# A change to a kernel

A Trainium2 kernel in raw Bass. Each change is traced through the code before it is run; then its result is given, and at the end why.

## The inputs

The reference program's inputs, by name, type and shape:

~~~text
x: float32 [32, 64, 128]
ctx_768: float32 [32, 64, 96]
L0_xattn_Wq: float32 [128, 1024]
L0_xattn_Wk: float32 [96, 1024]
L0_xattn_Wv: float32 [96, 1024]
L0_xattn_Wo: float32 [1024, 128]
L0_xattn_bo: float32 [128]
L0_ffn_Wg: float32 [128, 16]
L0_ffn_bg: float32 [16]
L0_ffn_W1: float32 [16, 128, 512]
L0_ffn_b1: float32 [16, 512]
L0_ffn_W2: float32 [16, 512, 128]
L0_ffn_b2: float32 [16, 128]
L1_xattn_Wq: float32 [128, 128]
L1_xattn_Wk: float32 [128, 96]
L1_xattn_Wv: float32 [128, 96]
L1_xattn_Wo: float32 [128, 128]
L1_xattn_bo: float32 [128]
L1_ffn_Wqkv: float32 [6, 128, 3072]
L1_ffn_q_scale: float32 [6, 64]
L1_ffn_k_scale: float32 [6, 64]
L1_ffn_Wo: float32 [6, 1024, 128]
L1_ffn_ln_g: float32 [6, 128]
L1_ffn_ln_b: float32 [6, 128]
L1_ffn_W1: float32 [6, 128, 682]
L1_ffn_b1: float32 [6, 682]
L1_ffn_W2: float32 [6, 341, 128]
L1_ffn_b2: float32 [6, 128]
~~~

## The kernel

This version passes the check below. Parts that the changes do not touch are left out, as marked.

~~~python
from contextlib import ExitStack
import numpy as np
import concourse.bass as bass
from concourse import mybir
F32 = mybir.dt.float32
BF16 = mybir.dt.bfloat16
I32 = mybir.dt.int32
ALU = mybir.AluOpType
ACT = mybir.ActivationFunctionType
AX_X = mybir.AxisListType.X
P = 128
D = 128
BATCH, SEQ = 32, 64
TILES = BATCH * SEQ // P
CTX_D = 96
HEADS, HEAD_D = 16, 64
INNER = HEADS * HEAD_D
PAIRS = HEADS // 2
XHEADS, XHEAD_D = 4, 32
EXPERTS, HIDDEN = 16, 512
CAP = BATCH * SEQ // EXPERTS
SLOTS = EXPERTS * CAP
DEPTH = 6
WINDOW = 32
FF = D * 4 * 2 // 3
FF_CHUNKS = 3
# ... lines 27 to 31 left out
C_IDENT, C_SHIFT, C_TRI, C_ONES, C_MASK = 0, 128, 256, 384, 512
C_ROPE, C_EXPERT, C_END = 1024, 1280, 1296
B_MOE1, B_FF1, B_LNG, B_LNB, B_END = 0, 64, 100, 106, 112
# ... lines 35 to 38 left out
class Queue:
    def __init__(self, counts):
        self.steps, self.waited, self.counts = [], {}, counts
    def wait(self, *marks):
        for m in marks:
            if isinstance(m, (list, tuple)):
                self.wait(*m)
            elif m is not None and self.waited.get(m.sem, 0) < m.value:
                self.waited[m.sem] = m.value
                self.steps.append((None, m.sem, m.value))
    def do(self, instruction, sem=None, by=1):
        self.steps.append((instruction, sem, by))
        if sem is None:
            return None
        self.counts[sem] = self.counts.get(sem, 0) + by
        return Mark(sem, self.counts[sem])
# ... lines 55 to 62 left out
class Ring:
    def __init__(self, buffers):
        self.buffers, self.free, self.turn = buffers, [[] for _ in buffers], -1
    def take(self):
        self.turn = (self.turn + 1) % len(self.buffers)
        free, self.free[self.turn] = self.free[self.turn], None
        assert free is not None, "a buffer is taken before its last use is written down"
        return self.turn, self.buffers[self.turn], free
    def done(self, n, *marks):
        self.free[n] = list(marks)
def build(nc, t, out):
    counts = {}
    pe, act, dve, pool, sp = (Queue(counts) for _ in range(5))
    ctx = ExitStack()
    with ctx:
        def sb(name, shape, dt=F32):
            return ctx.enter_context(nc.sbuf_tensor(name, shape, dt))
        x = sb("x", [P, TILES, D])
        x_in = sb("x_in", [P, TILES, D])
        ctx_t = sb("ctx_t", [CTX_D, BATCH * SEQ])
        const = sb("const", [P, C_END])
        cols = sb("cols", [P, B_END])
        rows = sb("rows", [1, R_END])
        scales = sb("scales", [P, 2, DEPTH, HEAD_D])
        rope = sb("rope", [P, DEPTH, 4, HEAD_D])
        mask_b = sb("mask_b", [P, 512], BF16)
        ident_b = sb("ident_b", [P, P], BF16)
        tri_b = sb("tri_b", [P, P], BF16)
        ones_b = sb("ones_b", [P, P], BF16)
        w_in = [sb(f"w_in{n}", [P, 3 * INNER]) for n in range(2)]
        w_out = [sb(f"w_out{n}", [P, PAIRS, D]) for n in range(2)]
        w_ff1 = [sb(f"w_ff1{n}", [P, 2 * FF_CHUNKS, P]) for n in range(2)]
        w_ff2 = [sb(f"w_ff2{n}", [P, FF_CHUNKS, D]) for n in range(2)]
        wx = sb("wx", [P, 4, D])
# ... lines 97 to 103 stand in the diff
        r_sq = ring("sq", 2, [P, INNER])
        r_cos = ring("cos", 4, [P, INNER])
        r_sin = ring("sin", 2, [P, INNER])
        r_norm = ring("norm", 2, [P, 3, 2, HEADS])
        wide_rings = {
            "q": ring("qt", 1, [P, PAIRS, P]), "k": ring("kt", 1, [P, PAIRS, P]), "v": ring("v", 4, [P, INNER]),
            "p": ring("p", 2, [P, INNER]), "pt": ring("pt", 1, [P, INNER]), "ot": ring("ot", 1, [P, PAIRS, P])}
        narrow_rings = {
            "q": ring("xqt", 2, [P, 1, P]), "k": ring("xkt", 2, [P, 1, P]), "v": ring("xv", 3, [P, D]),
            "p": ring("xp", 2, [P, 2 * P]), "pt": ring("xpt", 1, [P, 2 * P]), "ot": ring("xot", 1, [P, 1, P])}
        rings_of = {"A": wide_rings, "L": wide_rings, "X": narrow_rings}
        r_soft = ring("soft", 5, [P, 3 * HEADS])
        r_ffx = ring("ffx", 1, [P, GROUP * P])
        r_gate = ring("gate", 2, [P, GROUP * P])
        r_hid = ring("hid", 1, [P, FF_CHUNKS, GROUP * P])
        r_big = Ring([ctx.enter_context(nc.psum_tensor(f"big{i}", [P, 1024], F32)) for i in range(3)])
        r_small = Ring([ctx.enter_context(nc.psum_tensor(f"small{i}", [P, 512], F32)) for i in range(2)])
        ident = const[:, C_IDENT:C_IDENT + P]
        shift = const[:, C_SHIFT:C_SHIFT + P]
        ones_row = const[0:1, C_ONES:C_ONES + P]
        m_const = sp.do(lambda e: e.dma_start(const[:, :], t["const"]), "const_loaded", 16)
        x_loaded = []
        x_d = t["x"].rearrange("(t p) d -> p t d", p=P)
        for q in range(4):
            a, b = 4 * q, 4 * q + 4
            x_loaded += 4 * [sp.do(lambda e, a=a, b=b: e.dma_start(x[:, a:b, :], x_d[:, a:b, :]),
                                   f"x_loaded{q}", 16)]
        for n, name in enumerate(("wq", "wk", "wv")):
            k = D if n == 0 else CTX_D
            m_wa = sp.do(lambda e, n=n, k=k, name=name: e.dma_start(
                w_in[1][0:k, n * INNER:(n + 1) * INNER], t[name]), "first_weights", 16)
        m_wa = sp.do(lambda e: e.dma_start(
            w_out[1][:, :, :], t["wo"].rearrange("(j p) n -> p j n", p=P)), "first_weights", 16)
        m_ctx = sp.do(lambda e: e.dma_start(ctx_t[:, :], t["ctx_t"]), "context_loaded", 16)
        for dst, src in ((cols[:, :], t["cols"]), (rows[:, :], t["rows"]), (wx[:, :, :], t["wx"]),
                         (wg[:, :], t["wg"]), (scales[:, :, :, :], t["scales"].to_broadcast([P, 2, DEPTH, HEAD_D]))):
            m_param = sp.do(lambda e, dst=dst, src=src: e.dma_start(dst, src), "parameters_loaded", 16)
        layer_free = [[], []]
        layer_loaded = {}
        def load_layer(n):
            b = n % 2
            sp.wait(layer_free[b])
            sem = f"layer_weights{b}"
            sp.do(lambda e: e.dma_start(w_in[b][:, :], t["wqkv"][n]), sem, 16)
            sp.do(lambda e: e.dma_start(w_out[b][:, :, :], t["lwo"][n].rearrange("(j p) n -> p j n", p=P)), sem, 16)
            sp.do(lambda e: e.dma_start(w_ff1[b][:, :, :], t["ff1"][n]), sem, 16)
            layer_loaded[n] = sp.do(lambda e: e.dma_start(
# ... lines 151 to 153 left out
        for dst, at, n in ((mask_b, C_MASK, 512), (ident_b, C_IDENT, P), (tri_b, C_TRI, P), (ones_b, C_ONES, P)):
            m_bf = dve.do(lambda e, dst=dst, at=at, n=n: e.tensor_copy(dst[:, :], const[:, at:at + n]), "bf16_constants")
        pool.wait(m_const, m_param)
        for n in range(DEPTH):
            for s in range(2):
                base = const[:, C_ROPE + 2 * s * HEAD_D:C_ROPE + 2 * (s + 1) * HEAD_D]
                m_rope = pool.do(lambda e, n=n, s=s, base=base: e.tensor_tensor(
                    rope[:, n, 2 * s, :], base[:, 0:HEAD_D], scales[:, s, n, :], ALU.mult), "rope_tables")
                half = HEAD_D // 2
                for h in range(2):
                    m_rope = pool.do(lambda e, n=n, s=s, base=base, h=h: e.tensor_tensor(
                        rope[:, n, 2 * s + 1, h * half:(h + 1) * half],
                        base[:, HEAD_D + h * half:HEAD_D + (h + 1) * half],
                        scales[:, s, n, (1 - h) * half:(2 - h) * half], ALU.mult), "rope_tables")
        x_ready = list(x_loaded)
        x_read = [[] for _ in range(TILES)]
        exp_tables = lambda: act.do(lambda e: e.preload_act_table_set("natural_log_exp_and_others"))
        exp_tables()
        def norm_factors(src, mark):
            sn, st, sfree = r_stat.take()
            dve.wait(mark, sfree)
            m = dve.do(lambda e: e.bn_stats(st[:, 0:6], src), "norm_stats")
            dve.wait(m)
            m = dve.do(lambda e: e.bn_aggr(st[:, 6:8], st[:, 0:6]), "norm_stats")
            act.wait(m)
            m = act.do(lambda e: e.activation(st[:, 8:9], st[:, 7:8], ACT.Ln, bias=st[:, 9:10]), "log")
            act.wait(m)
            m = act.do(lambda e: e.activation(st[:, 8:9], st[:, 8:9], ACT.Exp, scale=-0.5), "inverse_root")
            return sn, st, m
        def layer_norm(src, factors, place=None):
            sn, st, m = factors
            n, xn, free = r_xn.take() if place is None else (None, None, None)
            dve.wait(m, free)
            dst = xn[:, :] if place is None else place
            m = dve.do(lambda e: e.tensor_scalar(dst, src, st[:, 6:7], st[:, 8:9], ALU.subtract, ALU.mult),
                       "normalized")
            r_stat.done(sn, m)
            return n, xn, m
        for st in r_stat.buffers:
            m_eps = dve.do(lambda e, st=st: e.memset(st[:, 9:10], LN_EPS), "epsilon")
        act.wait(m_eps)
        floor_shift = sb("floor_shift", [P, 1])
        m_fs = dve.do(lambda e: e.memset(floor_shift[:, :], 0.5 * LN_SHIFT * float(np.log(2.0))), "epsilon")
        act.wait(m_fs)
        def transposed(src, mark):
            ps_n, ps, ps_free = r_small.take()
            pe.wait(mark, ps_free, m_const)
            m_read = pe.do(lambda e: e.transpose(ps[:, 0:P], src, ident), "tile_turned")
            n, xt, free = r_xt.take()
            act.wait(m_read, free)
            m = act.do(lambda e: e.activation(xt[:, :], ps[:, 0:P], ACT.Copy), "tile_copied")
            r_small.done(ps_n, m)
            return n, xt, m, m_read
        def evacuate(ps_n, ps, width, ring_to, mark, sem):
            n, dst, free = ring_to.take()
            flat = dst[:, :] if len(dst.shape) == 2 else dst[:, :, :].rearrange("p a b -> p (a b)")
            act.wait(mark, free)
# ... lines 211 to 219 stand in the diff
            i = s["tile"]
            ps_n, ps, ps_free = r_small.take()
            pe.wait(x_ready[i], ps_free)
            pe.do(lambda e: e.matmul(ps[0:64, 0:P], x[:, i, 0:64], ident, start=True, stop=True))
            m = pe.do(lambda e: e.matmul(ps[64:128, 0:P], x[:, i, 64:128], shift, start=True, stop=True),
                      "shifted")
            x_read[i] = [m]
            n, xt, free = r_xt.take()
            act.wait(m, free)
            m = act.do(lambda e: e.activation(xt[:, :], ps[:, 0:P], ACT.Copy), "tile_copied")
            r_small.done(ps_n, m)
            s["xt_n"], s["xt"], s["xt_m"] = n, xt, m
        def project_cross(s, which):
            i, first = s["tile"], s["kind"] == "A"
            n_out = PAIRS if first else 1
            ps_n, ps, free = r_big.take()
            pe.wait(free, s["xt_m"], m_ctx, m_wa if first else m_param)
            if which == "q":
                rhs, k = s["xt"][:, :], D
            else:
                rhs, k = ctx_t[:, i * P:(i + 1) * P], CTX_D
            off = 0 if which == "q" else INNER
            for j in range(n_out):
                lhs = w_in[1][0:k, off + j * P:off + (j + 1) * P] if first else wx[0:k, 0 if which == "q" else 1, :]
                m = pe.do(lambda e, j=j, lhs=lhs: e.matmul(ps[:, j * P:(j + 1) * P], lhs, rhs, start=True, stop=True),
                          "cross_projected" if j == n_out - 1 else None)
            if which == "q":
                r_xt.done(s["xt_n"], m)
            s[which + "_n"], s[which], s[which + "_m"] = evacuate(
                ps_n, ps, n_out * P, rings_of[s["kind"]][which], m, which + "_ready")
        def project_cross_v(s):
            i, first = s["tile"], s["kind"] == "A"
            ps_n, ps, free = r_big.take()
            pe.wait(free, m_ctx, m_wa if first else m_param)
            lhs = ctx_t[:, i * P:(i + 1) * P]
            if first:
# ... lines 256 to 259 left out
            else:
                m = pe.do(lambda e: e.matmul(ps[:, 0:D], lhs, wx[0:CTX_D, 2, :], start=True, stop=True), "v_projected")
            s["v_n"], s["v"], s["v_m"] = evacuate(ps_n, ps, INNER if first else D, rings_of[s["kind"]]["v"], m, "v_ready")
        def project_layer(s, which):
            b, col = s["layer"] % 2, {"q": 0, "k": 1, "v": 2}[which]
            ps_n, ps, free = r_big.take()
            pe.wait(free, s["xt_m"], layer_loaded[s["layer"]])
            for c in range(2):
                at = col * INNER + c * 512
                m = pe.do(lambda e, c=c, at=at: e.matmul(ps[:, c * 512:(c + 1) * 512], s["xt"][:, :],
                                                         w_in[b][:, at:at + 512], start=True, stop=True),
                          "rows_projected" if c else None)
            if which == "v":
                r_xt.done(s["xt_n"], m)
                s["v_n"], s["v"], s["v_m"] = evacuate(ps_n, ps, INNER, wide_rings["v"], m, "v_ready")
                return
            s[which + "_raw"] = evacuate(ps_n, ps, INNER, r_raw, m, "rows_raw")
        def rotate(s, which):
# ... lines 278 to 281 left out
            table = rope[:, s["layer"], 2 * col, None, :].to_broadcast([P, HEADS, HEAD_D])
            sine = rope[:, s["layer"], 2 * col + 1, :].rearrange("p (s d) -> p s d", s=2)[:, None, :, :].to_broadcast(
                [P, HEADS, 2, HEAD_D // 2])
            c_n, cs, c_free = r_cos.take()
            s_n, sn, s_free = r_sin.take()
            dve.wait(raw_m, c_free, s_free, m_rope)
            m_cos = dve.do(lambda e: e.tensor_tensor(heads(cs[:, :]), heads(raw[:, :]), table, ALU.mult), "rotated")
            m_sin = dve.do(lambda e: e.tensor_tensor(halves(sn[:, :]), halves(raw[:, :])[:, :, ::-1, :], sine, ALU.mult),
                           "rotated")
            pool.wait(m_sin)
            m_add = pool.do(lambda e: e.tensor_tensor(cs[:, :], cs[:, :], sn[:, :], ALU.add), "rotation_added")
            r_sin.done(s_n, m_add)
            s[which + "_raw"] = (raw_n, raw, raw_m, m_sin)
            s[which + "_rows"] = [c_n, cs, m_add]
        def square(s, which):
            raw_n, raw, raw_m, m_sin = s[which + "_raw"]
            sq_n, sq, sq_free = r_sq.take()
            act.wait(raw_m, sq_free)
            m = act.do(lambda e: e.activation(sq[:, :], raw[:, :], ACT.Square), "squared")
            r_raw.done(raw_n, m_sin, m)
            s[which + "_sq"] = (sq_n, sq, m)
        def sum_squares(s, which):
# ... lines 304 to 309 left out
            s["norm_m"] = dve.do(lambda e: e.tensor_reduce(
                nm[:, 0, col, :], sq[:, :].rearrange("p (h d) -> p h d", d=HEAD_D), AX_X, ALU.add), "norm_summed")
            r_sq.done(sq_n, s["norm_m"])
        def inverse_norms(s):
# ... lines 314 to 320 left out
            s["norm_m"] = act.do(lambda e: e.activation(nm[:, 2, :, :], nm[:, 1, :, :], ACT.Exp,
                                                        bias=floor_shift[:, :], scale=-0.5), "inverse_root")
        def scale_rows(s, which):
            c_n, cs, m_add = s[which + "_rows"]
            n_n, nm, _ = s["norm"]
# ... lines 326 to 334 left out
        def turn(s, which):
            c_n, cs, m_rows = s[which + "_rows"]
            ps_n, ps, free = r_big.take()
# ... lines 338 to 344 left out
        def scores(s):
# ... lines 346 to 351 left out
            ps_n, ps, free = r_big.take()
            pe.wait(free, s["q_m"], s["k_m"])
            qt, kt = s["q"], s["k"]
            if masked:
                pe.wait(m_bf)
# ... lines 357 to 390 left out
        def exponentials(s):
# ... lines 392 to 395 left out
        def normalize(s):
            p_n, p, t_n, sm, m, width, groups, _ = s["soft"]
# ... lines 398 to 409 left out
        def turn_probabilities(s):
            p_n, p, width = s["soft"][0], s["soft"][1], s["soft"][5]
            rings = rings_of[s["kind"]]
            ps_n, ps, free = r_big.take()
# ... lines 414 to 419 left out
        def weigh(s):
# ... lines 421 to 423 left out
            ps_n, ps, free = r_big.take()
            pe.wait(free, s["pt_m"], s["v_m"])
            for n in range(pairs):
                for h in range(2):
                    for b in range(2):
                        j = n
                        head = 2 * j + h
                        lo, at = (h * hd, b * 512 + j * SEQ) if wide else (head * hd, b * 512)
# ... lines 432 to 448 left out
        def output(s):
            i, kind = s["tile"], s["kind"]
            o = s["o"]
            ps_n, ps, free = r_small.take()
            pe.wait(free, s["o_m"], m_const, m_param)
            if kind != "L":
                at = R_BO0 if kind == "A" else R_BO1
# ... lines 456 to 463 left out
            dve.wait(m, x_read[i], x_ready[i])
            x_ready[i] = dve.do(lambda e: e.tensor_tensor(x[:, i, :], x[:, i, :], ps[:, 0:D], ALU.add), "x_updated")
            r_small.done(ps_n, x_ready[i])
            if kind == "X":
                pool.wait(x_ready[i])
                m_kept = pool.do(lambda e: e.tensor_copy(x_in[:, i, :], x[:, i, :]), "x_kept")
                dve.wait(m_kept)
                x_ready[i] = layer_norm(x[:, i, :], norm_factors(x[:, i, :], x_ready[i]), place=x[:, i, :])[2]
            s["done"] = m
        def ff_input(s):
            i = s["tile"]
            ps_n, ps, free = r_small.take()
            pe.wait(x_ready[i], free)
# ... lines 477 to 482 left out
            r_small.done(ps_n, m1)
            s["xs"] = (n, xs, norm_factors(xs[:, :], m2))
        def ff_norm(s):
            n, xs, factors = s["xs"]
            xn_n, xn, m = layer_norm(xs[:, :], factors)
            r_xs.done(n, m)
            s["xn"] = (xn_n, xn, m)
        def ff_turn(s):
            xn_n, xn, m = s["xn"]
            layer, g, k = s["layer"], s["group"], s["tile"] % GROUP
            ps_n, ps, free = r_small.take()
            pe.wait(m, free)
            m = pe.do(lambda e: e.transpose(ps[:, 0:P], xn[:, :], ident), "tile_turned")
            r_xn.done(xn_n, m)
            if k == 0:
                g["fx_n"], g["fx"], g["fx_free"] = r_ffx.take()
            act.wait(m, g["fx_free"], m_param)
            fx = g["fx"]
            g["fx_m"] = act.do(lambda e: e.activation(
                fx[:, k * P:(k + 1) * P], ps[:, 0:P], ACT.Identity, bias=cols[:, B_LNB + layer:B_LNB + layer + 1],
                scale=cols[:, B_LNG + layer:B_LNG + layer + 1]), "tile_copied")
            r_small.done(ps_n, g["fx_m"])
        def ff_hidden(s):
# ... lines 506 to 509 left out
            g["h_n"], hid, h_free = r_hid.take()
            g["h"] = hid
            for c in range(FF_CHUNKS):
                ps_n, ps, free = r_big.take()
# ... lines 514 to 518 left out
                at = B_FF1 + 2 * FF_CHUNKS * layer + c
                g_n, gate, g_free = r_gate.take()
                act.wait(m, g_free)
                m_g = act.do(lambda e, ps=ps, at=at, gate=gate: e.activation(
                    gate[:, :], ps[:, 0:512], ACT.Gelu,
                    bias=cols[:, at + FF_CHUNKS:at + FF_CHUNKS + 1]), "gated")
                dve.wait(m_g, h_free)
                g["h_m"] = dve.do(lambda e, ps=ps, at=at, gate=gate, c=c: e.scalar_tensor_tensor(
                    out=hid[:, c, :], in0=ps[:, 512:1024], scalar=cols[:, at:at + 1], in1=gate[:, :],
                    op0=ALU.add, op1=ALU.mult), "hidden_ready")
                r_gate.done(g_n, g["h_m"])
                r_big.done(ps_n, g["h_m"])
            exp_tables()
            r_ffx.done(g["fx_n"], m)
        def ff_output(s):
            layer, i, g = s["layer"], s["tile"], s["group"]
            k, hid = i % GROUP, g["h"]
            ps_n, ps, free = r_small.take()
            pe.wait(free, g["h_m"])
            at = R_FF2 + layer * D
            pe.do(lambda e: e.matmul(ps[:, 0:D], ones_row, rows[:, at:at + D], start=True, stop=False))
            for c in range(FF_CHUNKS):
                m = pe.do(lambda e, c=c: e.matmul(ps[:, 0:D], hid[:, c, k * P:(k + 1) * P], w_ff2[layer % 2][:, c, :],
                                                  start=False, stop=(c == FF_CHUNKS - 1)),
                          "ff_projected" if c == FF_CHUNKS - 1 else None)
            dve.wait(m, x_read[i])
            x_ready[i] = dve.do(lambda e: e.tensor_tensor(x[:, i, :], x[:, i, :], ps[:, 0:D], ALU.add), "x_updated")
            r_small.done(ps_n, x_ready[i])
            if k == GROUP - 1:
                r_hid.done(g["h_n"], m)
            if i == TILES - 1 and layer + 2 < DEPTH:
                layer_free[layer % 2] = [m]
                load_layer(layer + 2)
            if layer == DEPTH - 1:
                pool.wait(x_ready[i])
                m = pool.do(lambda e: e.tensor_tensor(x_in[:, i, :], x_in[:, i, :], x[:, i, :], ALU.add),
                            "result_ready")
                sp.wait(m)
# ... lines 557 to 568 stand in the diff
        answers = t["answers"]
        m_z = pool.do(lambda e: e.memset(zeros, 0.0), "zeros")
        sp.wait(m_z)
        d_v = dispatched.rearrange("(h p s) d -> h p (s d)", h=2, p=P)
        for h in range(2):
            m_clear = sp.do(lambda e, h=h: e.dma_start(d_v[h], zeros), "dispatch_cleared", 16)
        m_zero_row = sp.do(lambda e: e.dma_start(answers[SLOTS:SLOTS + 1, :], zeros_buf[0:1, 0, 0:D]), "zero_row", 16)
        r_hid.done(zeros_n, m_clear, m_zero_row)
        expert_w = {}
        def load_expert(e_id):
            n1, both, free1 = r_cos.take()
            n2, b2, free2 = r_b2.take()
            w1, w2 = both[:, 0:HIDDEN], both[:, HIDDEN:].rearrange("p (c d) -> p c d", d=D)
            sp.wait(free1, free2)
            sem = f"expert_weights{n1}"
            sp.do(lambda e: e.dma_start(w1, t["mw1"][e_id]), sem, 16)
            sp.do(lambda e: e.dma_start(b2[:, :], t["mb2"][e_id:e_id + 1, :]), sem, 16)
            m = sp.do(lambda e: e.dma_start(w2, t["mw2"][e_id].rearrange("(c p) d -> p c d", p=P)), sem, 16)
# ... lines 587 to 732 stand in the diff
                    if 0 <= step - lag < len(items):
                        stage(items[step - lag])
        project = lambda which: lambda s: (project_layer if s["kind"] == "L" else project_cross)(s, which)
        turn_of = lambda which: lambda s: turn(s, which)
# ... lines 737 to 801 stand in the diff
        sems = {name: ctx.enter_context(nc.semaphore(name)) for name in counts}
        block = ctx.enter_context(nc.Block())
        @block.sync
        def _(e):
            sp.play(e, sems)
        @block.scalar
        def _(e):
            act.play(e, sems)
        @block.gpsimd
        def _(e):
            pool.play(e, sems)
        @block.vector
        def _(e):
            dve.play(e, sems)
        @block.tensor
        def _(e):
            pe.play(e, sems)
def shape_constants():
    f = np.float32
    c = np.zeros((P, C_END), f)
    tok = np.arange(P)
    c[:, C_IDENT:C_IDENT + P] = np.eye(P)
    c[:, C_SHIFT:C_SHIFT + P] = (tok[:, None] + 1 == tok[None, :]) & (tok[None, :] % SEQ != 0)
    c[:, C_TRI:C_TRI + P] = tok[:, None] < tok[None, :]
# ... lines 826 to 839 left out
    c[:, C_EXPERT:C_EXPERT + EXPERTS] = np.arange(EXPERTS)
    return c
def kernel(**inputs):
# ... lines 843 to 846 left out
    ff1 = np.zeros((DEPTH, D, 2, FF_CHUNKS * P), np.float32)
    ff1[:, :, :, :FF] = v["L1_ffn_W1"].reshape(DEPTH, D, 2, FF)
    ffb = np.zeros((DEPTH, 2, FF_CHUNKS * P), np.float32)
    ffb[:, :, :FF] = v["L1_ffn_b1"].reshape(DEPTH, 2, FF)
    ff2 = np.zeros((DEPTH, FF_CHUNKS * P, D), np.float32)
    ff2[:, :FF] = v["L1_ffn_W2"]
    cols = np.concatenate([
        v["L0_ffn_b1"].reshape(EXPERTS * HIDDEN // P, P).T,
# ... lines 855 to 857 left out
    wx = np.zeros((P, 4, D), np.float32)
# ... lines 859 to 861 left out
    arrays = {
        "const": shape_constants(),
        "x": v["x"].reshape(-1, D),
        "ctx_t": np.ascontiguousarray(v["ctx_768"].reshape(-1, CTX_D).T),
        "wq": v["L0_xattn_Wq"], "wk": v["L0_xattn_Wk"], "wv": v["L0_xattn_Wv"], "wo": v["L0_xattn_Wo"],
        "cols": np.ascontiguousarray(cols), "rows": np.ascontiguousarray(rows), "wx": wx,
        "wg": v["L0_ffn_Wg"],
        "scales": np.stack([v["L1_ffn_q_scale"], v["L1_ffn_k_scale"]])[None],
        "wqkv": v["L1_ffn_Wqkv"], "lwo": v["L1_ffn_Wo"],
        "ff1": ff1.reshape(DEPTH, D, chunks, P), "ff2": ff2,
# ... lines 872 to 874 left out
    t = {name: nc.dram_tensor(name + "_dram", a.shape, mybir.dt.from_np(a.dtype), kind="ExternalInput").ap()
         for name, a in arrays.items()}
    t["dispatched"] = nc.dram_tensor("dispatched", [SLOTS, D], F32, kind="Internal").ap()
    t["answers"] = nc.dram_tensor("answers", [SLOTS + 1, D], F32, kind="Internal").ap()
    out = nc.dram_tensor("out_dram", [BATCH * SEQ, D], F32, kind="ExternalOutput").ap()
    build(nc, t, out)
    r = run_bass_kernel_spmd(nc, [{name + "_dram": a for name, a in arrays.items()}], core_ids=[0])
    return r.results[0]["out_dram"].reshape(BATCH, SEQ, D)
~~~

## The check

Each version is built for the chip and then run in the instruction-level simulator with its race detector on. The run must end, and the outputs must be finite and agree with the reference within bounds. A version can fail by a data race, a semaphore race, a deadlock, NaN or inf, wrong values, a read of memory that it has not written, or a refusal by the build. The simulator fills memory that was never written with NaN and refuses most reads of bytes that still belong to an earlier tile.

## Change 1, to the kernel above

~~~diff
--- before.py
+++ after.py
@@ -97,7 +97,7 @@
         wg = sb("wg", [D, EXPERTS])
         def ring(name, n, shape, dt=F32):
             return Ring([sb(f"{name}{i}", shape, dt) for i in range(n)])
-        r_stat = ring("stat", 4, [P, 12])
+        r_stat = ring("stat", 8, [P, 12])
         r_xn = ring("xn", 4, [P, D])
         r_xt = ring("xt", 5, [P, P])
         r_raw = ring("raw", 2, [P, INNER])
@@ -211,9 +211,11 @@
             m = act.do(lambda e: e.activation(flat[:, 0:width], ps[:, 0:width], ACT.Copy), sem)
             r_big.done(ps_n, m)
             return n, dst, m
-        def input_cross(s):
+        def input_factors(s):
             i = s["tile"]
-            n, xn, m = layer_norm(x[:, i, :], norm_factors(x[:, i, :], x_ready[i]))
+            s["factors"] = norm_factors(x[:, i, :], x_ready[i])
+        def input_turn(s):
+            n, xn, m = layer_norm(x[:, s["tile"], :], s["factors"])
             s["xt_n"], s["xt"], s["xt_m"], m_read = transposed(xn[:, :], m)
             r_xn.done(n, m_read)
         def input_layer(s):
@@ -557,12 +559,12 @@
                 s["stored"] = sp.do(lambda e: e.dma_start(out[i * P:(i + 1) * P, :], x_in[:, i, :]), "stored", 16)
         r_xs = ring("xs", 2, [P, D])
         logits = sb("logits", [P, TILES, EXPERTS])
-        onehot = sb("onehot", [P, TILES, EXPERTS])
+        work = ring("route_work", 2, [P, EXPERTS])
         onehot_b = sb("onehot_b", [P, TILES, EXPERTS], BF16)
+        chosen_b = sb("chosen_b", [P, TILES, EXPERTS], BF16)
         top = sb("top", [P, 8, TILES])
         slot = sb("slot", [P, 2, TILES], I32)
         r_b2 = ring("moe_b2", 4, [1, D])
-        r_row = ring("moe_row", 2, [P, D])
         zeros_n, zeros_buf, _ = r_hid.take()
         zeros = zeros_buf[:, 0:2, :].rearrange("p a b -> p (a b)")
         dispatched = t["dispatched"]
@@ -587,146 +589,168 @@
             expert_w[e_id] = (n1, w1, w2, n2, b2, m)
         for e_id in range(4):
             load_expert(e_id)
-        raw_logits = sb("raw_logits", [P, TILES, EXPERTS])
-        def route_norm(s):
+        def route_factors(s):
             i = s["tile"]
-            s["kept"] = layer_norm(x[:, i, :], norm_factors(x[:, i, :], x_ready[i]), place=x_in[:, i, :])[2]
+            s["factors"] = norm_factors(x[:, i, :], x_ready[i])
+        def route_turn(s):
+            i = s["tile"]
+            s["kept"] = layer_norm(x[:, i, :], s["factors"], place=x_in[:, i, :])[2]
+            s["rt_n"], s["rt"], s["rt_m"], _ = transposed(x_in[:, i, :], s["kept"])
         def route_logits(s):
             i = s["tile"]
-            xt_n, xt, m_t, _ = transposed(x_in[:, i, :], s["kept"])
             ps_n, ps, free = r_small.take()
-            pe.wait(m_t, free, m_param)
-            pe.do(lambda e: e.matmul(ps[:, 0:EXPERTS], xt[:, :], wg[:, :], start=True, stop=False))
+            pe.wait(s["rt_m"], free, m_param)
+            pe.do(lambda e: e.matmul(ps[:, 0:EXPERTS], s["rt"][:, :], wg[:, :], start=True, stop=False))
             m = pe.do(lambda e: e.matmul(ps[:, 0:EXPERTS], ones_row, rows[:, R_BG:R_BG + EXPERTS],
                                          start=False, stop=True), "logits_ready")
-            r_xt.done(xt_n, m)
+            r_xt.done(s["rt_n"], m)
             dve.wait(m)
-            s["logits"] = dve.do(lambda e: e.tensor_copy(raw_logits[:, i, :], ps[:, 0:EXPERTS]), "logits_copied")
+            s["logits"] = dve.do(lambda e: e.tensor_copy(logits[:, i, :], ps[:, 0:EXPERTS]), "logits_copied")
             r_small.done(ps_n, s["logits"])
-        def routed(tiles):
-            lgv = raw_logits[:, :, :]
-            m_l = [s["logits"] for s in tiles]
-            kept = [s["kept"] for s in tiles]
-            def chain(fn, *marks):
-                dve.wait(*marks)
-                m = dve.do(fn, "routing")
-                dve.wait(m)
-                return m
+        def chain(fn, *marks):
+            dve.wait(*marks)
+            m = dve.do(fn, "routing")
+            dve.wait(m)
+            return m
+        def route_choice(s):
+            i = s["tile"]
+            expert = const[:, C_EXPERT:C_EXPERT + EXPERTS]
+            w_n, w, w_free = work.take()
+            chain(lambda e: e.tensor_reduce(top[:, 0, i:i + 1], logits[:, i, :], AX_X, ALU.max), s["logits"], w_free)
+            chain(lambda e: e.tensor_scalar(w[:, :], logits[:, i, :], top[:, 0, i:i + 1], -64.0, ALU.is_ge, ALU.mult))
+            chain(lambda e: e.tensor_tensor(w[:, :], w[:, :], expert, ALU.add))
+            chain(lambda e: e.tensor_reduce(top[:, 3, i:i + 1], w[:, :], AX_X, ALU.min))
+            chain(lambda e: e.tensor_scalar(top[:, 3, i:i + 1], top[:, 3, i:i + 1], 64.0, None, ALU.add))
+            m = chain(lambda e: e.tensor_scalar(onehot_b[:, i, :], expert, top[:, 3, i:i + 1], None, ALU.is_equal))
+            s["choice"] = m
+            if i + 1 < TILES:
+                m = chain(lambda e: e.tensor_tensor(chosen_b[:, i + 1, :], chosen_b[:, i, :], onehot_b[:, i, :],
+                                                    ALU.add))
+            work.done(w_n, m)
+        def route_count(s):
+            i = s["tile"]
+            s["count_n"], ps, free = r_small.take()
+            s["count"] = ps
+            pe.wait(s["choice"], free, m_bf)
+            pe.do(lambda e: e.matmul(ps[:, 0:EXPERTS], tri_b[:, :], onehot_b[:, i, :], start=True, stop=False))
+            s["count_m"] = pe.do(lambda e: e.matmul(ps[:, 0:EXPERTS], ones_b[:, :], chosen_b[:, i, :],
+                                                    start=False, stop=True), "earlier_counted")
+        def route_slot(s):
+            i = s["tile"]
+            ps = s["count"]
+            w_n, w, w_free = work.take()
+            m = chain(lambda e: e.tensor_tensor(w[:, :], ps[:, 0:EXPERTS], onehot_b[:, i, :], ALU.mult),
+                      s["count_m"], w_free)
+            r_small.done(s["count_n"], m)
+            m = chain(lambda e: e.tensor_reduce(top[:, 4, i:i + 1], w[:, :], AX_X, ALU.add))
+            work.done(w_n, m)
+            chain(lambda e: e.tensor_scalar(top[:, 5, i:i + 1], top[:, 3, i:i + 1], float(CAP),
+                                            top[:, 4, i:i + 1], ALU.mult, ALU.add))
+            chain(lambda e: e.tensor_scalar(top[:, 6, i:i + 1], top[:, 4, i:i + 1], float(CAP), float(2 * SLOTS),
+                                            ALU.is_ge, ALU.mult))
+            chain(lambda e: e.tensor_tensor(top[:, 5, i:i + 1], top[:, 5, i:i + 1], top[:, 6, i:i + 1], ALU.add))
+            m = chain(lambda e: e.tensor_copy(slot[:, 0, i:i + 1], top[:, 5, i:i + 1]))
+            pool.wait(m, m_clear, s["kept"])
+            s["dispatched"] = pool.do(lambda e: e.indirect_dma_start(
+                out=dispatched, out_offset=bass.IndirectOffsetOnAxis(ap=slot[:, 0, i:i + 1], axis=0),
+                in_=x_in[:, i, :], in_offset=None, bounds_check=SLOTS - 1, oob_is_err=False), "dispatched", 16)
+            chain(lambda e: e.tensor_scalar(top[:, 7, i:i + 1], top[:, 5, i:i + 1], float(SLOTS), None, ALU.min))
+            s["slot"] = chain(lambda e: e.tensor_copy(slot[:, 1, i:i + 1], top[:, 7, i:i + 1]))
+        m_chosen = dve.do(lambda e: e.memset(chosen_b[:, 0, :], 0.0), "epsilon")
+        dve.wait(m_chosen)
+        def gates(tiles):
             whole = [P, TILES, EXPERTS]
-            spread = lambda n: top[:, n, :, None].to_broadcast(whole)
-            expert = const[:, C_EXPERT:C_EXPERT + EXPERTS]
-            experts = expert[:, None, :].to_broadcast(whole)
-            chain(lambda e: e.tensor_reduce(top[:, 0, :], lgv, AX_X, ALU.max), m_l)
-            m = chain(lambda e: e.tensor_tensor(logits[:, :, :], lgv, spread(0), ALU.subtract))
+            m = chain(lambda e: e.tensor_tensor(logits[:, :, :], logits[:, :, :],
+                                                top[:, 0, :, None].to_broadcast(whole), ALU.subtract))
             act.wait(m)
-            m_e = act.do(lambda e: e.activation(onehot[:, :, :], logits[:, :, :], ACT.Exp), "gate_exponentials")
-            chain(lambda e: e.tensor_reduce(top[:, 1, :], onehot[:, :, :], AX_X, ALU.add), m_e)
+            m = act.do(lambda e: e.activation(logits[:, :, :], logits[:, :, :], ACT.Exp), "gate_exponentials")
+            chain(lambda e: e.tensor_reduce(top[:, 1, :], logits[:, :, :], AX_X, ALU.add), m)
             chain(lambda e: e.reciprocal(top[:, 2, :], top[:, 1, :]))
-            chain(lambda e: e.tensor_scalar(logits[:, :, :], logits[:, :, :], 0.0, -64.0, ALU.is_ge, ALU.mult))
-            chain(lambda e: e.tensor_tensor(logits[:, :, :], logits[:, :, :], experts, ALU.add))
-            chain(lambda e: e.tensor_reduce(top[:, 3, :], logits[:, :, :], AX_X, ALU.min))
-            chain(lambda e: e.tensor_scalar(top[:, 3, :], top[:, 3, :], 64.0, None, ALU.add))
-            chain(lambda e: e.tensor_tensor(onehot[:, :, :], experts, spread(3), ALU.is_equal))
-            m = chain(lambda e: e.tensor_copy(onehot_b[:, :, :], onehot[:, :, :]))
+        QUARTER = EXPERTS // 4
+        tokens, replies = [], []
+        by_expert = lambda ap: ap.rearrange("(e p) d -> p e d", p=P)
+        def load_tokens(tiles):
+            sp.wait([s["dispatched"] for s in tiles])
+            for h in range(2):
+                tokens.append(r_raw.take())
+                replies.append(r_sin.take())
+                for q in range(2):
+                    first = (2 * h + q) * QUARTER
+                    sp.wait(tokens[h][2])
+                    m = sp.do(lambda e, h=h, q=q, first=first: e.dma_start(
+                        tokens[h][1][:, q * QUARTER * D:(q + 1) * QUARTER * D].rearrange("p (e d) -> p e d", d=D),
+                        by_expert(dispatched[first * CAP:(first + QUARTER) * CAP, :])), f"tokens_loaded{2 * h + q}", 16)
+                    for s in experts[first:first + QUARTER]:
+                        s["tokens_m"] = m
+        def expert_turn(s):
+            h, k = divmod(s["expert"], EXPERTS // 2)
+            n, buf, _ = tokens[h]
+            s["xt_n"], s["xt"], s["xt_m"], m = transposed(buf[:, k * D:(k + 1) * D], s["tokens_m"])
+            if k == EXPERTS // 2 - 1:
+                r_raw.done(n, m)
+        def expert_hidden(s):
+            w1, xt = expert_w[s["expert"]][1], s["xt"]
+            ps_n, ps, free = r_big.take()
+            pe.wait(free, s["xt_m"], expert_w[s["expert"]][5])
+            for c in range(HIDDEN // P):
+                m = pe.do(lambda e, c=c: e.matmul(
+                    ps[:, c * P:(c + 1) * P], w1[:, c * P:(c + 1) * P], xt[:, :], start=True, stop=True),
+                    "expert_hidden" if c == HIDDEN // P - 1 else None)
+            r_xt.done(s["xt_n"], m)
+            s["h_n"], hb, h_free = r_sq.take()
+            s["h"] = hb
+            act.wait(m, h_free, m_param)
+            for c in range(HIDDEN // P):
+                at = B_MOE1 + s["expert"] * (HIDDEN // P) + c
+                m = act.do(lambda e, c=c, at=at: e.activation(
+                    hb[:, c * P:(c + 1) * P], ps[:, c * P:(c + 1) * P], ACT.Relu, bias=cols[:, at:at + 1]),
+                    "expert_relu")
+            r_big.done(ps_n, m)
+            s["h_m"] = m
+        def expert_output(s):
+            n1, _, w2, n2, b2, _ = expert_w[s["expert"]]
+            hb = s["h"]
             ps_n, ps, free = r_small.take()
-            pv = ps[:, 0:TILES * EXPERTS].rearrange("p (t e) -> p t e", e=EXPERTS)
-            pe.wait(m, free, m_bf)
-            pe.do(lambda e: e.matmul(pv, tri_b[:, :], onehot_b[:, :, :], start=True, stop=True))
-            for i in range(TILES - 1):
-                rest = TILES - 1 - i
-                m = pe.do(lambda e, i=i, rest=rest: e.matmul(
-                    pv[:, i + 1:, :], ones_b[:, :], onehot_b[:, i:i + 1, :].to_broadcast([P, rest, EXPERTS]),
-                    start=False, stop=True, skip_group_check=True), "earlier_counted" if rest == 1 else None)
-            chain(lambda e: e.tensor_tensor(logits[:, :, :], pv, onehot[:, :, :], ALU.mult), m)
-            m = chain(lambda e: e.tensor_reduce(top[:, 4, :], logits[:, :, :], AX_X, ALU.add))
+            pe.wait(free, s["h_m"])
+            pe.do(lambda e: e.matmul(ps[:, 0:D], ones_row, b2[:, :], start=True, stop=False))
+            for c in range(HIDDEN // P):
+                m = pe.do(lambda e, c=c: e.matmul(
+                    ps[:, 0:D], hb[:, c * P:(c + 1) * P], w2[:, c, :], start=False, stop=(c == HIDDEN // P - 1)),
+                    "expert_output" if c == HIDDEN // P - 1 else None)
+            r_b2.done(n2, m)
+            r_cos.done(n1, m)
+            r_sq.done(s["h_n"], m)
+            h, k = divmod(s["expert"], EXPERTS // 2)
+            n, y, y_free = replies[h]
+            dve.wait(m, y_free)
+            m = dve.do(lambda e: e.tensor_copy(y[:, k * D:(k + 1) * D], ps[:, 0:D]), "answer_copied")
             r_small.done(ps_n, m)
-            chain(lambda e: e.tensor_scalar(top[:, 5, :], top[:, 3, :], float(CAP), None, ALU.mult))
-            chain(lambda e: e.tensor_tensor(top[:, 5, :], top[:, 5, :], top[:, 4, :], ALU.add))
-            chain(lambda e: e.tensor_scalar(top[:, 6, :], top[:, 4, :], float(CAP), float(2 * SLOTS),
-                                            ALU.is_ge, ALU.mult))
-            chain(lambda e: e.tensor_tensor(top[:, 5, :], top[:, 5, :], top[:, 6, :], ALU.add))
-            chain(lambda e: e.tensor_copy(slot[:, 0, :], top[:, 5, :]))
-            chain(lambda e: e.tensor_scalar(top[:, 7, :], top[:, 5, :], float(SLOTS), None, ALU.min))
-            m = chain(lambda e: e.tensor_copy(slot[:, 1, :], top[:, 7, :]))
-            pool.wait(m, m_clear)
-            for i in range(TILES):
-                pool.wait(kept[i])
-                m_disp = pool.do(lambda e, i=i: e.indirect_dma_start(
-                    out=dispatched, out_offset=bass.IndirectOffsetOnAxis(ap=slot[:, 0, i:i + 1], axis=0),
-                    in_=x_in[:, i, :], in_offset=None, bounds_check=SLOTS - 1, oob_is_err=False), "dispatched", 16)
-            m_ans = []
-            sp.wait(m_disp)
-            rows_in = {}
-            def load_rows(e_id):
-                n, xr, free = r_row.take()
-                sp.wait(free)
-                rows_in[e_id] = (n, xr, sp.do(lambda e: e.dma_start(xr[:, :], dispatched[e_id * CAP:(e_id + 1) * CAP, :]),
-                                              f"slots_loaded{n}", 16))
-            load_rows(0)
-            for x_id in range(EXPERTS):
-                if x_id + 1 < EXPERTS:
-                    load_rows(x_id + 1)
-                n, xr, m = rows_in[x_id]
-                n1, w1, w2, n2, b2, m_w = expert_w[x_id]
-                xt_n, xt, m_t, m_read = transposed(xr[:, :], m)
-                r_row.done(n, m_read)
-                ps_n, ps, free = r_big.take()
-                pe.wait(free, m_t, m_w)
-                for c in range(HIDDEN // P):
-                    m = pe.do(lambda e, c=c, ps=ps, w1=w1, xt=xt: e.matmul(
-                        ps[:, c * P:(c + 1) * P], w1[:, c * P:(c + 1) * P], xt[:, :], start=True, stop=True),
-                        "expert_hidden" if c == HIDDEN // P - 1 else None)
-                r_xt.done(xt_n, m)
-                h_n, hb, h_free = r_sq.take()
-                act.wait(m, h_free)
-                for c in range(HIDDEN // P):
-                    at = B_MOE1 + x_id * (HIDDEN // P) + c
-                    m = act.do(lambda e, c=c, ps=ps, hb=hb, at=at: e.activation(
-                        hb[:, c * P:(c + 1) * P], ps[:, c * P:(c + 1) * P], ACT.Relu, bias=cols[:, at:at + 1]),
-                        "expert_relu")
-                r_big.done(ps_n, m)
-                ps_n, ps, free = r_small.take()
-                pe.wait(free, m)
-                pe.do(lambda e, ps=ps, b2=b2: e.matmul(ps[:, 0:D], ones_row, b2[:, :],
-                                                       start=True, stop=False))
-                for c in range(HIDDEN // P):
-                    m = pe.do(lambda e, c=c, ps=ps, hb=hb, w2=w2: e.matmul(
-                        ps[:, 0:D], hb[:, c * P:(c + 1) * P], w2[:, c, :], start=False, stop=(c == HIDDEN // P - 1)),
-                        "expert_output" if c == HIDDEN // P - 1 else None)
-                r_b2.done(n2, m)
-                r_cos.done(n1, m)
-                r_sq.done(h_n, m)
-                y_n, y, y_free = r_xn.take()
-                dve.wait(m, y_free)
-                m = dve.do(lambda e, y=y, ps=ps: e.tensor_copy(y[:, :], ps[:, 0:D]), "answer_copied")
-                r_small.done(ps_n, m)
+            if k % QUARTER == QUARTER - 1:
+                first, at = s["expert"] + 1 - QUARTER, (k + 1 - QUARTER) * D
                 act.wait(m)
-                m = act.do(lambda e, x_id=x_id, y=y: e.dma_start(answers[x_id * CAP:(x_id + 1) * CAP, :], y[:, :]),
-                           f"answer_stored{y_n}", 16)
-                r_xn.done(y_n, m)
-                m_ans.append(m)
-                if x_id + 4 < EXPERTS:
-                    load_expert(x_id + 4)
-            answered.extend(m_ans[-len(r_xn.buffers):])
+                m = act.do(lambda e: e.dma_start(
+                    by_expert(answers[first * CAP:(first + QUARTER) * CAP, :]),
+                    y[:, at:at + QUARTER * D].rearrange("p (e d) -> p e d", d=D)), "answers_stored", 16)
+                if k == EXPERTS // 2 - 1:
+                    r_sin.done(n, m)
+                answered.append(m)
+            if s["expert"] + 4 < EXPERTS:
+                load_expert(s["expert"] + 4)
         answered = []
-        def fetch_answer(s):
-            i = s["tile"]
-            n, y, free = r_back.take()
-            pool.wait(free, answered, m_zero_row)
-            m = pool.do(lambda e: e.indirect_dma_start(
-                out=y[:, :], out_offset=None, in_=answers,
-                in_offset=bass.IndirectOffsetOnAxis(ap=slot[:, 1, i:i + 1], axis=0),
-                bounds_check=SLOTS, oob_is_err=False), f"answer_fetched{n}", 16)
-            s["back"] = (n, y, m)
+        def fetch_answers(tiles):
+            pool.wait([s["dispatched"] for s in tiles], [s["slot"] for s in tiles], answered, m_zero_row)
+            for s in tiles:
+                i = s["tile"]
+                s["back"] = pool.do(lambda e, i=i: e.indirect_dma_start(
+                    out=x_in[:, i, :], out_offset=None, in_=answers,
+                    in_offset=bass.IndirectOffsetOnAxis(ap=slot[:, 1, i:i + 1], axis=0),
+                    bounds_check=SLOTS, oob_is_err=False), f"answer_fetched{i % 4}", 16)
         def add_answer(s):
             i = s["tile"]
-            n, y, m = s["back"]
-            dve.wait(m)
+            dve.wait(s["back"])
             x_ready[i] = dve.do(lambda e: e.scalar_tensor_tensor(
-                out=x[:, i, :], in0=y[:, :], scalar=top[:, 2, i:i + 1], in1=x[:, i, :],
+                out=x[:, i, :], in0=x_in[:, i, :], scalar=top[:, 2, i:i + 1], in1=x[:, i, :],
                 op0=ALU.mult, op1=ALU.add), "x_updated")
-            r_back.done(n, x_ready[i])
-        r_back = ring("back", 4, [P, D])
         def run(stages):
             for step in range(max(len(items) + lag for _, items, lag in stages)):
                 for stage, items, lag in stages:
@@ -737,65 +761,78 @@
         first = [{"kind": "A", "tile": i} for i in range(TILES)]
         run([
             (scores, first, 2),
+            (route_logits, first, 5),
             (turn_probabilities, first, 3),
-            (input_cross, first, 0),
             (project("k"), first, 1),
+            (route_choice, first, 5),
             (exponentials, first, 2),
+            (input_factors, first, 0),
             (weigh, first, 3),
             (project("q"), first, 1),
             (normalize, first, 2),
-            (route_norm, first, 4),
+            (route_factors, first, 4),
+            (project_cross_v, first, 1),
+            (route_count, first, 5),
             (output, first, 3),
-            (project_cross_v, first, 1),
-            (route_logits, first, 4),
+            (route_slot, first, 5),
+            (input_turn, first, 0),
+            (route_turn, first, 4),
         ])
-        routed(first)
         layer_free[1] = [first[-1]["done"]]
+        experts = [{"expert": n} for n in range(EXPERTS)]
+        load_tokens(first)
+        gates(first)
+        run([
+            (expert_turn, experts, 0),
+            (expert_hidden, experts, 1),
+            (expert_output, experts, 2),
+        ])
+        fetch_answers(first)
         load_layer(1)
-        second = [{"kind": "X", "tile": i} for i in range(TILES)]
+        second = [{"kind": "X", "tile": i, "back": first[i]["back"]} for i in range(TILES)]
         groups = [[{} for _ in range(TILES // GROUP)] for _ in range(DEPTH)]
         layers = [{"kind": "L", "layer": n, "tile": i, "group": groups[n][i // GROUP]}
                   for n in range(DEPTH) for i in range(TILES)]
-        start = 8
+        start = 6
         of = lambda stage, which: lambda s: stage(s, which)
         run([
-            (fetch_answer, second, 0),
-            (add_answer, second, 2),
-            (input_cross, second, 3),
             (scores, layers, start + 2),
             (turn_probabilities, layers, start + 3),
-            (scores, second, 5),
+            (add_answer, second, 0),
+            (input_factors, second, 0),
+            (scores, second, 3),
             (project("q"), layers, start),
             (ff_input, layers, start + 4),
             (exponentials, layers, start + 2),
-            (exponentials, second, 5),
+            (exponentials, second, 3),
             (of(rotate, "q"), layers, start),
-            (turn_probabilities, second, 6),
+            (turn_probabilities, second, 4),
             (project("k"), layers, start),
             (normalize, layers, start + 2),
-            (normalize, second, 5),
+            (normalize, second, 3),
             (of(rotate, "k"), layers, start),
             (ff_norm, layers, start + 4),
             (of(square, "q"), layers, start),
             (weigh, layers, start + 3),
             (ff_hidden, layers, start + 5),
-            (project_cross_v, second, 4),
-            (project("q"), second, 4),
-            (project("k"), second, 4),
+            (input_turn, second, 1),
+            (project("k"), second, 2),
+            (project_cross_v, second, 2),
+            (project("q"), second, 2),
             (project("v"), layers, start),
             (of(square, "k"), layers, start),
             (of(sum_squares, "q"), layers, start),
+            (ff_output, layers, start + 8),
             (turn_of("q"), layers, start + 1),
             (turn_of("k"), layers, start + 1),
-            (weigh, second, 6),
+            (weigh, second, 4),
             (of(sum_squares, "k"), layers, start),
             (inverse_norms, layers, start),
             (of(scale_rows, "q"), layers, start),
             (of(scale_rows, "k"), layers, start),
-            (ff_output, layers, start + 8),
             (ff_turn, layers, start + 4),
             (output, layers, start + 3),
-            (output, second, 6),
+            (output, second, 4),
             (input_layer, layers, start - 1),
         ])
         sp.wait(layers[-1]["stored"])
~~~

### Trace

1. Hunks, in order.
 - `r_stat` goes from 4 to 8 buffers.
 - `input_cross` splits into `input_factors` and `input_turn`.
 - `onehot`, `raw_logits`, `r_row` and `r_back` go. `work` (2 x [P,16]) and `chosen_b` (bf16) come.
 - Routing becomes per tile: `route_factors`, `route_turn`, `route_logits`, `route_choice`, `route_count`, `route_slot`. It touches `top`, `slot`, `r_small`, and semaphores `routing`, `earlier_counted`, `dispatched`.
 - `gates` is batched over `logits`.
 - `load_tokens` uses `r_raw` and `r_sin`, with semaphores `tokens_loaded0..3`.
 - Expert stages use `r_xt`, `r_big`, `r_sq`, `r_small`, and semaphore `answers_stored`.
 - `fetch_answers` gathers into `x_in`, on `answer_fetched{i % 4}`.
 - The schedules change and `start` becomes 6.

2. Space. Per partition, two 1024 B tensors, 1024 B of rows and 2048 B of `back` leave. 512 B of `chosen_b`, 128 B of `work` and 192 B of stats arrive. The total shrinks.

3. Is a `r_stat` buffer retaken before `done`? In a first-run step the takes are `input_factors(i)` and `route_factors(i-4)`, and both are closed by `input_turn` and `route_turn` in the same step. In the second run `input_factors` is held until the next step, with `ff_input` and `output` X takes between. That is at most a few of 8, and the epsilon column is set for every buffer by the loop over `r_stat.buffers`. Closed.

4. `r_small` has 2 buffers. `route_count` takes one and holds it until `route_slot`. Between them only `output` takes the other, and it calls `r_small.done`. No assert fires. In the PE queue the count waits on `s["choice"]`, produced by DVE instructions written earlier in the step, so there is no cycle.

5. Routing arithmetic. `chosen_b[:, 0, :]` is memset and DVE waits on it. Tile 0 writes `chosen_b[:, 1, :]`, tile 7 writes index 8, and tile 15 skips by `i + 1 < TILES`. Entries are at most 15, exact in bf16. The count is strict-lower within the tile plus the ones matmul over earlier tiles, `start=True` then `start=False` on the same 16 columns. PE's wait is on `choice(i)`. `chosen_b[i]` was written by an earlier `routing` increment in `route_choice(i-1)`, so the mark covers it. Slot = expert*128 + rank, plus 4096 for overflow; min with 2048 gives the zero row. The values agree with the old form.

6. `gates` subtracts the maximum in place, ACT writes `logits`, DVE sums after the wait, and the reciprocal fills `top[:, 2]`. `top[:, 0]` is not overwritten. Correct.

7. Experts. `load_tokens` takes both `r_raw` and both `r_sin` buffers, released at experts 7 and 15. The layers run only afterwards. `r_sq` is held by experts e and e-1 only, which is 2 buffers: `expert_hidden(e)` takes before `expert_output(e-1)` calls done, but e-2 was done a step earlier. `r_cos` buffers are returned before `load_expert(e+4)`. No deadlock appears.

8. `x_in` as gather destination: `fetch_answers` waits for all dispatches (which read `x_in`), and the slot chains follow the transposes and logits. `add_answer` reads `x_in` on DVE before the later `x_kept` copy, which waits on `x_ready`. No missing edge in the intended order. Whether the marks really prove completion is the next question.

9. Semaphore `answer_fetched0`. The loop is `for s in tiles:` with one `pool.do(... indirect_dma_start ...)` each, under a single wait before the loop. Tiles 0, 4, 8 and 12 all increment `answer_fetched0`, giving marks 16, 32, 48 and 64. The removed code waited on `free` of `r_back`, filled by `r_back.done(n, x_ready[i])`. Tile 4's fetch therefore could not be issued until tile 0's had landed and been used. The new code has no such wait, so all 16 gathers can be in flight.

10. What does `dve.wait(s["back"])` prove for tile 0? It waits for value 16. A DMA posts its 16 as up to 16 separate +1 increments from engines that finish independently. The Trainium skill's DMA page says two DMAs in flight sharing one semaphore can let the earlier wait pass on the later one's early completions. Twelve from tile 0 plus four from tile 4 meet 16 while parts of `x_in[:, 0, :]` are unwritten. Tile 4's wait for 32 has the same fault against tiles 8 and 12. Only tile 12's 64 is a full total. The same page says DMAs through one queue are not ordered in completion, so Pool's issue order does not close it.

11. `dispatched` now. Formerly only `sp.wait(m_disp)`, the total 256, was awaited. `sp.wait([s["dispatched"] for s in tiles])` adds one step per rising value: 16, 32, up to 256. Between two dispatches Pool waits on slot, `m_clear` and `kept`, none of which depends on the earlier dispatch landing. So the wait for 16 can be met by increments of tile 1's DMA. The last wait at 256 still orders the data, so this one harms no bytes, yet it is a wait that different increments can meet.

12. `answers_stored` has four ACT stores with marks 16, 32, 48, 64, and `pool.wait(... answered ...)` takes all in turn. No store waits for the previous one. `r_sin.done(n, m)` also records 32 for h=0, which stores of h=1 can help reach. The old per-buffer `answer_stored{y_n}` reissued only after its buffer was free.

13. `tokens_loaded{2 * h + q}` has one DMA per semaphore, and that is sound. `x_loaded{q}`, `first_weights` and `stored` are either one DMA each or awaited at the total in the printed lines.

14. Weighing. Arithmetic, rings, space and order of first writes hold. The fault is partial-total waits on semaphores shared by concurrent DMAs: met first at SP's wait for 16 on `dispatched`, then `answers_stored`, and with real data at risk on `answer_fetched0..3`. With the race detector on, a semaphore race is the expected report. The remaining doubt is whether the detector treats same-queue DMAs as ordered.

Verdict before the run: it fails with a semaphore race (chance of passing: 20 in 100).

### Result

The version failed with a semaphore race.

~~~text
SemaphoreRace: Pool (I-5109) increments semaphore 146:dispatched from 16 to 32 and is not ordered after SP (I-95)'s wait for it >= 16, which can be met by Pool (I-5102) (incremented it to 16) and also by this update: on hardware the wait may pass after either.
~~~

## Trying a fix

Step 11 found it: SP's wait for 16 on `dispatched` (I-95) can be met by Pool I-5109, 16 to 32. A repair must await totals only there and in `fetch_answers`, and mend steps 10 and 12: a semaphore per gather, and per-half store totals.

~~~diff
--- before.py
+++ after.py
@@ -671,5 +671,5 @@
         by_expert = lambda ap: ap.rearrange("(e p) d -> p e d", p=P)
         def load_tokens(tiles):
-            sp.wait([s["dispatched"] for s in tiles])
+            sp.wait(tiles[-1]["dispatched"])
             for h in range(2):
                 tokens.append(r_raw.take())
@@ -731,13 +731,13 @@
                 m = act.do(lambda e: e.dma_start(
                     by_expert(answers[first * CAP:(first + QUARTER) * CAP, :]),
-                    y[:, at:at + QUARTER * D].rearrange("p (e d) -> p e d", d=D)), "answers_stored", 16)
+                    y[:, at:at + QUARTER * D].rearrange("p (e d) -> p e d", d=D)), f"answers_stored{h}", 16)
                 if k == EXPERTS // 2 - 1:
                     r_sin.done(n, m)
-                answered.append(m)
+                    answered.append(m)
             if s["expert"] + 4 < EXPERTS:
                 load_expert(s["expert"] + 4)
         answered = []
         def fetch_answers(tiles):
-            pool.wait([s["dispatched"] for s in tiles], [s["slot"] for s in tiles], answered, m_zero_row)
+            pool.wait(tiles[-1]["dispatched"], [s["slot"] for s in tiles], answered, m_zero_row)
             for s in tiles:
                 i = s["tile"]
@@ -745,5 +745,5 @@
                     out=x_in[:, i, :], out_offset=None, in_=answers,
                     in_offset=bass.IndirectOffsetOnAxis(ap=slot[:, 1, i:i + 1], axis=0),
-                    bounds_check=SLOTS, oob_is_err=False), f"answer_fetched{i % 4}", 16)
+                    bounds_check=SLOTS, oob_is_err=False), f"answer_fetched{i}", 16)
         def add_answer(s):
             i = s["tile"]
~~~

`dispatched` is awaited only at 256, each `answers_stored` half only at 32, and each gather alone at 16, so no uncounted increment can meet a wait. The half's mark covers both stores that read its `r_sin` buffer. Thirteen semaphores are added; the message's number 146 leaves likely room below 256. The main risk is a second fault in the reordered stages that this one hid. Chance of passing: 84 in 100.

The patched version passed the check.

The run confirms that no reported race remains and that thirteen more semaphores fit; the patched version was not run on a chip. The patch cures the fault and keeps every overlap of the change. "must await totals only" is too strong: the partial waits would also be sound if Pool waited for each dispatch to land before it issued the next, but that gives up their overlap. No run tested the gather and store hunks alone.

## Why change 1 failed

Unless the waiter already knows the count reached, a wait for a count of DMA increments is sound only if each increment it did not count comes after the wait or after the increments it did count. `Queue.wait` turns a list of rising marks into one step per mark, so all but the last are partial totals, and between two dispatches Pool waits on nothing that shows the earlier one landed.

Before the change the single `sp.wait(m_disp)` asked for the total. For the reported pair no data is at risk, since SP still waits for 256 before it loads tokens. On `answer_fetched{i % 4}` (not run as a report) stale data is possible on a chip.

The trace in hindsight. Step 11 decided it, and it also judged rightly that the final 256 protects the data.

Step 12 holds: stores of h=1 can help the count reach 32, and Pool's list of 16, 32, 48, 64 has partial totals. The recorded mark of 32 puts no data at risk, though: DVE awaits it in `rotate`, after `add_answer` has waited on gathers that Pool issued only once `answers_stored` stood at 64, so by then all four stores have landed. The patched version replaces that list with one total of 32 per half.

The fault of steps 9 and 10 is absent from the patched version, which has one gather per semaphore. The first result settles the doubt of step 14: the checker does not take these DMAs, issued from one queue, as ordered.

To carry over. When per-tile DMAs share one semaphore and are issued without waiting for each other, check that every wait asks for the total of all that can be issued before that wait has passed, unless the waiter already knows its count reached; a list of marks expands into partial waits, and a partial wait that guards a read can expose stale data.
